# A change to a kernel

A Trainium2 kernel in Tile for eight cores. Each change is traced through the code before it is run; then its result is given, and at the end why.

## The inputs

From the reference program:

~~~python
kernel_name = 'mk_decoder_postln_d1_seqx_r8_105677'
~~~

The reference program's inputs, by name, type and shape, before any split over the cores:

~~~text
x: bfloat16 [32, 128, 128]
ctx_1024: bfloat16 [32, 128, 128]
L0_attn_wq: bfloat16 [16, 128, 8]
L0_attn_bq: bfloat16 [16, 1, 8]
L0_attn_wk: bfloat16 [16, 128, 8]
L0_attn_bk: bfloat16 [16, 1, 8]
L0_attn_wv: bfloat16 [16, 128, 8]
L0_attn_bv: bfloat16 [16, 1, 8]
L0_attn_wo: bfloat16 [128, 128]
L0_attn_bo: bfloat16 [128]
L0_xattn_Wk: bfloat16 [8, 8]
L0_xattn_Wq: bfloat16 [8, 8]
L0_xattn_Wv: bfloat16 [8, 8]
L0_xattn_Wo: bfloat16 [128, 128]
L0_ffn_W1: bfloat16 [512, 128]
L0_ffn_b1: bfloat16 [512]
L0_ffn_W2: bfloat16 [128, 512]
L0_ffn_b2: bfloat16 [128]
~~~

## The kernel

This version passes the check below. Lines that stand in the diff are not repeated here, as marked.

~~~python
import numpy as np
import ml_dtypes
from concourse import mybir
import concourse.bass as bass
from concourse.libnrt import PhysicalAddress, get_dma_mask_from_physical, logical_to_physical_core_id
BF = mybir.dt.bfloat16
F32 = mybir.dt.float32
F16 = mybir.dt.float16
ACT = mybir.ActivationFunctionType
ALU = mybir.AluOpType
AX = mybir.AxisListType
SQ8 = float(1.0 / np.sqrt(8.0))
EPS = 1e-5
def input_shard_spec():
    s = ("core_a", "core_b", "hbm")
    return {"x": (s, None, None), "ctx_1024": (s, None, None)}
def _consts():
    p = np.arange(128)
    ident = np.eye(128, dtype=np.float32)
    blk = ((p[:, None] // 8) == (p[None, :] // 8)).astype(np.float32)
    mask4 = (((p[:, None] // 8) % 4) == np.arange(4)[None, :]).astype(np.float32)
    cb = np.concatenate([ident, blk], axis=1).astype(ml_dtypes.bfloat16)
    cf = np.concatenate([ident, mask4], axis=1).astype(np.float32)
    return cb, cf
def kernel(tc, ins, outs):
    nc = tc.nc
    x, ctx = ins["x"], ins["ctx_1024"]
    out = outs[0]
    cb_np, cf_np = _consts()
    cb_d = nc.inline_tensor(cb_np, name="cb_tab")
    cf_d = nc.inline_tensor(cf_np, name="cf_tab")
    from contextlib import ExitStack
    es = ExitStack()
    cst = es.enter_context(tc.sbuf_pool(name="cst", bufs=1))
    wk2 = es.enter_context(tc.sbuf_pool(name="wk2", bufs=2))
    wk4 = es.enter_context(tc.sbuf_pool(name="wk4", bufs=4))
    ps_s = es.enter_context(tc.psum_pool(name="ps_s", bufs=3))
    ps_m = es.enter_context(tc.psum_pool(name="ps_m", bufs=1))
    def T(shape, dt, name):
        return cst.tile(shape, dt, name=name)
    x_sb = T([128, 4, 128], BF, "x_sb")
    ctx_sb = T([128, 4, 128], BF, "ctx_sb")
    blk_sb = T([128, 128], BF, "blk_sb")
    idf_sb = T([128, 128], F32, "idf_sb")
    mask4 = T([128, 4], F32, "mask4")
    wq_sb = T([128, 16, 8], BF, "wq_sb")
    wk_sb = T([128, 16, 8], BF, "wk_sb")
    wv_sb = T([128, 16, 8], BF, "wv_sb")
    bv_sb = T([128, 128], BF, "bv_sb")
    wo_sb = T([128, 128], BF, "wo_sb")
    xwo_sb = T([128, 128], BF, "xwo_sb")
    xw8 = T([8, 3, 8], BF, "xw8")
    w1_sb = T([128, 4, 128], BF, "w1_sb")
    b1_sb = T([128, 4], BF, "b1_sb")
    w2_sb = T([128, 512], BF, "w2_sb")
    b2_sb = T([128, 128], BF, "b2_sb")
    rows = T([128, 3, 128], BF, "rows")
    E0 = T([128, 512], BF, "E0")
    idb_t = T([128, 128], BF, "idb")
    idb = idb_t[:]
    idf = idf_sb[:]
    blk = blk_sb[:]
    PE_, ACT_, DVE_, POOL_, SP_ = (mybir.EngineType.PE, mybir.EngineType.Activation, mybir.EngineType.DVE,
                                   mybir.EngineType.Pool, mybir.EngineType.SP)
    def psb(shape, dt, name):
        return ps_s.tile(shape, dt, name=name, tag="s")
# ... lines 67 to 74 stand in the diff
    nc.sync.dma_start(wq_sb[:], ins["L0_attn_wq"][:, :, :].rearrange("h d e -> d h e"))
    nc.sync.dma_start(wk_sb[:], ins["L0_attn_wk"][:, :, :].rearrange("h d e -> d h e"))
    for i, nm in enumerate(("L0_attn_bq", "L0_attn_bk")):
        nc.sync.dma_start(rows[0:1, i, :], ins[nm][:, :, :].rearrange("h o e -> o (h e)"))
    nc.sync.dma_start(x_sb[:, 1:4, :], xr[:, 1:4, :])
    nc.sync.dma_start(wv_sb[:], ins["L0_attn_wv"][:, :, :].rearrange("h d e -> d h e"))
# ... lines 81 to 90 stand in the diff
    nc.sync.dma_start(w2_sb[:], ins["L0_ffn_W2"][:, :])
    nc.sync.dma_start(idf_sb[:], cf_d[:, 0:128])
    nc.sync.dma_start(b1_sb[:], ins["L0_ffn_b1"][:].rearrange("(c p) -> p c", p=128))
    nc.sync.dma_start(b2_sb[:], ins["L0_ffn_b2"][:].partition_broadcast(128))
    warm = T([128, 1], F32, "warm")
    nc.vector.memset(warm[:], 0.0)
    nc.vector.memset(E0[:], 0.0)
    nc.vector.memset(E0[0:1, 0:384], 1.0)
    wdump = T([128, 1], F32, "wdump")
    nc.scalar.activation(wdump[:], warm[:], ACT.Exp)
    nc.gpsimd.memset(idb, 0.0)
    nc.gpsimd.affine_select(out=idb, in_=idb, compare_op=ALU.not_equal, fill=1.0, base=0,
                            pattern=[[-1, 128]], channel_multiplier=1)
    nhalf = T([128, 4], F32, "nhalf")
    nc.gpsimd.memset(nhalf[:], -0.5)
    eps4 = T([128, 4], F32, "eps4")
    nc.gpsimd.memset(eps4[:], EPS)
    V9 = T([128, 4, 16, 9], BF, "V9")
# ... lines 109 to 116 stand in the diff
    nc.gpsimd.memset(neg[:], -1536.0)
    c1536 = T([128, 1], F32, "c1536")
    nc.gpsimd.memset(c1536[:], 1536.0)
    c0255 = T([128, 2], F32, "c0255")
    nc.gpsimd.memset(c0255[:, 0:1], 0.0)
    nc.gpsimd.memset(c0255[:, 1:2], 255.0)
    wq2 = wq_sb[:].rearrange("p h e -> p (h e)")
    wk2_ = wk_sb[:].rearrange("p h e -> p (h e)")
# ... lines 125 to 131 stand in the diff
    ub = psb([128, 128], F32, "ub")
    uc = psb([128, 2, 512], F32, "uc")
    def filler(t, n, w=512):
        for _ in range(n):
            nc.tensor.matmul(t[:, 0:w], E0[:, 384:512], E0[:, 0:w], start=True, stop=True)
# ... lines 137 to 146 stand in the diff
    nc.tensor.matmul(ub[:], wk2_, xT[:, b0], start=True, stop=False)
    nc.tensor.matmul(ub[:], rows[:, 1, :], E0[:, b0], start=False, stop=True)
    def qmask(o, src):
        nc.vector.tensor_tensor(o, src.unsqueeze(1).to_broadcast([128, 4, 128]),
                                mask4[:].unsqueeze(2).to_broadcast([128, 4, 128]), ALU.mult)
    qmask(Qm[:, :, b0], ua[:])
    nc.scalar.activation(KT[:, b0], ub[:], ACT.Copy)
    for b in range(1, 4):
        nc.tensor.transpose(bfv(1, 0, 384)[:, 128 * (b - 1):128 * b], x_sb[:, b, :], idb)
    nc.vector.tensor_copy(xT[:, b13], bfv(1, 0, 384))
    KKm = T([128, 4, 512], BF, "KKm")
    x1 = T([128, 4, 128], BF, "x1")
    x1T = T([128, 4, 128], BF, "x1T")
    x2 = T([128, 4, 128], F32, "x2")
    stat = T([128, 2, 4], F32, "stat")
    wo2T = T([128, 128], BF, "wo2T")
    PT, units, On, OT, Ysb, rd, mv, rs = {}, {}, {}, {}, {}, {}, {}, {}
    def S(k):
# ... lines 165 to 172 stand in the diff
                nc.tensor.matmul(t[:, g % 2], KT[r, bs], Qm[r, :, bs], start=True, stop=True, tile_position=(32 * g, 0))
        else:
            for j in range(4):
                for g in (2 * u, 2 * u + 1):
                    r = slice(32 * g, 32 * g + 32)
                    nc.tensor.matmul(t[:, g % 2, j, :], KKm[r, j, bs], x1T[r, n - 4, :], start=True, stop=True,
                                     tile_position=(32 * g, 0))
    def Ex(k):
        n, u = k // 2, k % 2
        if u == 0:
# ... lines 183 to 221 stand in the diff
        sts[n] = wk2.tile([128, 6], F32, name="st", tag="st")
        nc.vector.bn_stats(sts[n][:], Yv[n])
    def bna(n):
# ... lines 225 to 234 stand in the diff
        else:
            eng = nc.gpsimd if n < 7 else nc.vector
            eng.tensor_scalar(x2[:, n - 4, :], Yv[n], mv[n][:, 0:1], rs[n][:, 0:1], ALU.subtract, ALU.mult)
    def mmx(n):
        mms[n] = wk2.tile([128, 2], F32, name="mm", tag="mm")
        nc.vector.tensor_reduce(mms[n][:, 0:1], Yv[n], AX.X, ALU.max)
        nc.vector.tensor_reduce(mms[n][:, 1:2], Yv[n], AX.X, ALU.min)
# ... lines 242 to 263 stand in the diff
    def v_side():
        nc.vector.tensor_tensor(V9[:, :, :, 0:8], M[1][:].rearrange("p (b h e) -> p b h e", b=4, e=8),
                                bv_sb[:].rearrange("p (h e) -> p h e", e=8).unsqueeze(1).to_broadcast([128, 4, 16, 8]),
                                ALU.add)
    def wo_side():
        nc.tensor.transpose(bfv(0, 0, 128), wo_sb[:], idb)
        nc.vector.tensor_copy(woT[:], bfv(0, 0, 128))
    cT = T([128, 512], BF, "cT")
    w8 = T([8, 3, 16, 8], BF, "w8")
    id8 = T([8, 16, 8], BF, "id8")
    BDM2 = T([128, 2, 128], BF, "BDM2")
    BDM, BDv = BDM2[:, 0, :], BDM2[:, 1, :]
    KKT = T([128, 512], BF, "KKT")
    xwoT = T([128, 128], BF, "xwoT")
    r2 = lambda ap: ap.rearrange("p h e -> p (h e)")
# ... lines 279 to 287 stand in the diff
    def c_side1():
        for b in range(4):
            nc.tensor.transpose(bfv(1, 0, 512)[:, 128 * b:128 * b + 128], ctx_sb[:, b, :], idb)
# ... lines 291 to 311 stand in the diff
    sw = T([128, 2], F32, "sw")
    isw = T([128, 2], F32, "isw")
# ... lines 314 to 363 stand in the diff
    c_side_pool()
    for n in range(0, 8):
        Ex(2 * n)
# ... lines 367 to 465 stand in the diff
        nc.vector.reciprocal(inv[:], s[:])
        return g, s, inv
    def scal2(g, s, inv, k):
        z = T([128, 1], F32, f"z{k}")
        nc.vector.tensor_scalar(z[:], g[:, 1:2], inv[:, 0:1], -255.0, ALU.mult, ALU.mult)
        l16 = T([128, 1], F16, f"l16{k}")
        nc.vector.tensor_scalar(l16[:], z[:], -255.0, 1536.0, ALU.max, ALU.add)
        lo = T([128, 2], F32, f"lo{k}")
        nc.vector.scalar_tensor_tensor(lo[:], l16[:].to_broadcast([128, 2]), 1536.0, c0255[:], ALU.min, ALU.add)
        return lo
    def scal3(s, k):
# ... lines 477 to 503 stand in the diff
    xa = T([128, 512], F16, "xa")
    xq = T([128, 512], F16, "xq")
# ... lines 506 to 546 stand in the diff
    for p_ in range(2):
        nc.scalar.activation(ha[:, 2 * p_:2 * p_ + 2, 256:512], h[:, 2 * p_:2 * p_ + 2, 256:512], ACT.Identity,
                             bias=c1536[:, 0:1], scale=inv[:, 0:1])
    nc.vector.tensor_scalar(ha[:, :, 0:256], h[:, :, 0:256], inv[:, 0:1], 1536.0, ALU.mult, ALU.add)
    lo = scal2(g, s_, inv, 1)
    sx = scal3(s_, 1)
    y = [T([128, 2, 128], BF, f"y{j}") for j in range(2)]
    for j in range(2):
        cs = slice(256 * j, 256 * j + 256)
        if j == 0:
            nc.vector.tensor_scalar(hq[:, :, cs], ha[:, :, cs], lo[:, 0:1], lo[:, 1:2], ALU.max, ALU.min)
        else:
            for p_ in range(2):
                nc.vector.tensor_scalar(hq[:, 2 * p_:2 * p_ + 2, cs], ha[:, 2 * p_:2 * p_ + 2, cs], lo[:, 0:1], lo[:, 1:2],
                                        ALU.max, ALU.min)
        for i in range(2):
            t = 2 * j + i
            for c in range(4):
                nc.tensor.matmul(ops[j][:, i, :], hq[:, c, 128 * t:128 * t + 128], w2T[:, c, :], start=False, stop=(c == 3 and i == 1))
    eps1 = eps4[:, 0:1]
    pre = T([128, 4, 128], F32, "pre")
    mv3 = T([128, 4, 2], F32, "mv3")
    sd3 = T([128, 4], F32, "sd3")
    rs3 = T([128, 4], F32, "rs3")
    def ln3_a(j):
        for i in range(2):
            t = 2 * j + i
            nc.vector.scalar_tensor_tensor(pre[:, t, :], ops[j][:, i, :], sx[:, 0:1], x2b[:, t, :], ALU.mult, ALU.add)
        st = [wk4.tile([128, 6], F32, name="st3", tag="st3") for _ in range(2)]
        for i in range(2):
            nc.vector.bn_stats(st[i][:], pre[:, 2 * j + i, :])
        for i in range(2):
            nc.vector.bn_aggr(mv3[:, 2 * j + i, :], st[i][:])
        nc.scalar.activation(sd3[:, 2 * j:2 * j + 2], mv3[:, 2 * j:2 * j + 2, 1], ACT.Sqrt, bias=eps1)
    def ln3_b(j):
        nc.vector.reciprocal(rs3[:, 2 * j:2 * j + 2], sd3[:, 2 * j:2 * j + 2])
        for i in range(2):
# ... lines 584 to 595 stand in the diff
            r = arm.logical % 8
            phys = [logical_to_physical_core_id(arm.logical - r + i, 0) for i in range(8)]
            root = PhysicalAddress.from_phys(phys[0])
            masks = [get_dma_mask_from_physical(p, phys[0]) for p in phys]
            mask = masks[r]
            if r == 0:
                cc.wait_entry_barrier(synchronizes=[a[:] for a in ally])
            for j in range(2):
                if r:
                    cc.remote_dma(ally[j][:, r, :], y[j][:].rearrange("p i d -> p (i d)"), remote_sem=cc.sems[j],
                                  pid=root.pnc, routing_id=root.rid, dma_engine_mask=mask)
                else:
                    cc.wait_inc(cc.sems[j], sum(m.bit_count() for m in masks[1:]), acquire=[ally[j][:]])
    for j in range(2):
        nc.sync.dma_start(orr[:, 0, 256 * j:256 * j + 256], y[j][:].rearrange("p i d -> p (i d)"))
        nc.sync.dma_start(orr[:, 1:8, 256 * j:256 * j + 256], ally[j][:, 1:8, :])
    ms.__exit__(None, None, None)
    es.close()
~~~

## The check

Each version is built for the chip and then run in the instruction-level simulator with its race detector on. The run must end, and the outputs must be finite and agree with the reference within bounds. A version can fail by a data race, a semaphore race, a deadlock, NaN or inf, wrong values, a read of memory that it has not written, or a refusal by the build. The simulator fills memory that was never written with NaN and refuses most reads of bytes that still belong to an earlier tile. Tile gives a tile its slot at its first write; tiles of one tag take their slots in the order in which the code first writes them, while other ready work may be reordered; a deadlock over slots is found when the kernel is built.

## Change 1, to the kernel above

~~~diff
--- before.py
+++ after.py
@@ -67,8 +67,10 @@
     M = [ps_m.tile([128, 512], F32, name=f"M{i}") for i in range(2)]
     def bfv(i, lo, n):
         return M[i][:, lo:lo + n // 2].bitcast(BF)
-    ms = tc.manual_schedule(engines={PE_, ACT_, DVE_, POOL_, SP_})
+    ms = tc.manual_schedule(engines={PE_, ACT_, DVE_})
     ms.__enter__()
+    ms2 = tc.manual_schedule(engines={POOL_, SP_})
+    ms2.__enter__()
     nc.vector.memset(rows[:], 0.0)
     xr = x[:, :, :].rearrange("b t d -> t b d")
     nc.sync.dma_start(x_sb[:, 0:1, :], xr[:, 0:1, :])
@@ -81,10 +83,10 @@
     nc.sync.dma_start(bv_sb[:], ins["L0_attn_bv"][:, :, :].rearrange("h o e -> (h o e)").partition_broadcast(128))
     nc.sync.dma_start(wo_sb[:], ins["L0_attn_wo"][:, :])
     nc.sync.dma_start(rows[0:1, 2, :], ins["L0_attn_bo"][:].unsqueeze(0))
-    nc.sync.dma_start(ctx_sb[:], ctx[:, :, :].rearrange("b t d -> t b d"))
     nc.sync.dma_start(xw8[:, 0, :], ins["L0_xattn_Wk"][:, :])
     nc.sync.dma_start(xw8[:, 1, :], ins["L0_xattn_Wq"][:, :])
     nc.sync.dma_start(xw8[:, 2, :], ins["L0_xattn_Wv"][:, :])
+    nc.sync.dma_start(ctx_sb[:], ctx[:, :, :].rearrange("b t d -> t b d"))
     nc.sync.dma_start(blk_sb[:], cb_d[:, 128:256])
     nc.sync.dma_start(xwo_sb[:], ins["L0_xattn_Wo"][:, :])
     nc.sync.dma_start(w1_sb[:], ins["L0_ffn_W1"][:, :].rearrange("(c p) d -> p c d", p=128))
@@ -109,8 +111,7 @@
     C9 = T([128, 4, 16, 9], BF, "C9")
     nc.gpsimd.memset(V9[:, :, :, 8:9], 1.0)
     nc.gpsimd.memset(C9[:, :, :, 8:9], 1.0)
-    r255 = T([1, 128], F32, "r255")
-    nc.gpsimd.memset(r255[:], 1.0 / 255.0)
+    ally = [T([128, 8, 256], BF, f"ally{j}") for j in range(2)]
     r127 = T([2, 128], F32, "r127")
     nc.gpsimd.memset(r127[:], 1.0 / 127.0)
     neg = T([128, 512], F16, "neg")
@@ -125,7 +126,7 @@
     wv2 = wv_sb[:].rearrange("p h e -> p (h e)")
     xT = T([128, 512], BF, "xT")
     Qm = T([128, 4, 512], BF, "Qm")
-    QT = T([128, 384], BF, "QT")
+    QT = T([128, 256], BF, "QT")
     KT = T([128, 512], BF, "KT")
     woT = T([128, 128], BF, "woT")
     ua = psb([128, 128], F32, "ua")
@@ -137,10 +138,12 @@
     filler(uc[:, 0, :], 5)
     b0 = slice(0, 128)
     b1 = slice(128, 256)
+    mask4b = T([128, 4], BF, "mask4b")
     b13 = slice(128, 512)
     nc.tensor.transpose(bfv(0, 0, 128), x_sb[:, 0, :], idb)
     nc.vector.tensor_copy(xT[:, b0], bfv(0, 0, 128))
     nc.vector.tensor_reduce(mask4[:], idb.rearrange("p (g j e) -> p j g e", g=4, j=4), AX.XY, ALU.add)
+    nc.vector.tensor_copy(mask4b[:], mask4[:])
     filler(uc[:, 0, :], 2)
     nc.tensor.matmul(ua[:], wq2, xT[:, b0], start=True, stop=False)
     nc.tensor.matmul(ua[:], rows[:, 0, :], E0[:, b0], start=False, stop=True)
@@ -165,8 +168,6 @@
         n, u = k // 2, k % 2
         t = units[k] = psb([128, 2, 4, 128], F32, "sc")
         bs = slice(128 * (n % 4), 128 * (n % 4) + 128)
-        if k >= 2 and k % 2 == 0:
-            filler(t[:, 0].rearrange("p j q -> p (j q)"), 1)
         if n < 4:
             for g in (2 * u, 2 * u + 1):
                 r = slice(32 * g, 32 * g + 32)
@@ -183,39 +184,43 @@
             PT[n] = wk2.tile([128, 2, 8, 128], BF, name="PT", tag="PT")
         nc.scalar.activation(PT[n][:, u].rearrange("p h q -> p (h q)"),
                              units[k][:].rearrange("p a h q -> p (a h q)"), ACT.Exp, scale=SQ8)
-    def AV(n):
+    def AV(n, hs=range(16)):
         Vn = V9 if n < 4 else C9
-        for h in range(16):
-            nc.tensor.matmul(M[n % 2][:, 9 * h:9 * h + 9], PT[n][:, h // 8, h % 8, :], Vn[:, n % 4, h, :],
+        for h in hs:
+            nc.tensor.matmul(M[0][:, 9 * h:9 * h + 9], PT[n][:, h // 8, h % 8, :], Vn[:, n % 4, h, :],
                              start=True, stop=True)
+    O = M[0][:, 0:144].rearrange("p (h e) -> p h e", e=9)
+    rdall = T([128, 8, 16], F32, "rdall")
     def recip(n):
-        O = M[n % 2][:, 0:144].rearrange("p (h e) -> p h e", e=9)
-        rd[n] = wk2.tile([128, 16], F32, name="rd", tag="rd")
-        nc.vector.reciprocal(rd[n][:], O[:, :, 8])
+        nc.vector.reciprocal(rdall[:, n, :], O[:, :, 8])
     def omul(n):
-        O = M[n % 2][:, 0:144].rearrange("p (h e) -> p h e", e=9)
         On[n] = wk2.tile([128, 16, 8], BF, name="On", tag="On")
-        nc.vector.tensor_tensor(On[n][:], O[:, :, 0:8], rd[n][:].unsqueeze(2).to_broadcast([128, 16, 8]), ALU.mult)
+        nc.vector.tensor_tensor(On[n][:], O[:, :, 0:8], rdall[:, n, :].unsqueeze(2).to_broadcast([128, 16, 8]), ALU.mult)
     def OTt(n):
-        nc.tensor.transpose(bfv(n % 2, 144, 128), On[n][:].rearrange("p h e -> p (h e)"), idb)
+        nc.tensor.transpose(bfv(0, 144, 128), On[n][:].rearrange("p h e -> p (h e)"), idb)
     def OTc(n):
         OT[n] = wk2.tile([128, 128], BF, name="OT", tag="OT")
-        nc.vector.tensor_copy(OT[n][:], bfv(n % 2, 144, 128))
+        nc.vector.tensor_copy(OT[n][:], bfv(0, 144, 128))
+    def Yp(n):
+        return M[1][:, 128 * (n % 2):128 * (n % 2) + 128]
     def WO(n):
-        Y = M[n % 2][:, 208:336]
+        Y = Yp(n)
         if n < 4:
             nc.tensor.matmul(Y, E0[:, 0:128], rows[:, 2, :], start=True, stop=False)
             nc.tensor.matmul(Y, xT[:, 128 * n:128 * n + 128], idb, start=False, stop=False)
             nc.tensor.matmul(Y, OT[n][:], woT[:], start=False, stop=True)
+        elif n < 7:
+            nc.tensor.matmul(Y, OT[n][:], wo2T[:], start=True, stop=True)
         else:
-            nc.tensor.matmul(Y, OT[n][:], wo2T[:], start=True, stop=True)
+            nc.tensor.matmul(Y, x1T[:, n - 4, :], idb, start=True, stop=False)
+            nc.tensor.matmul(Y, OT[n][:], wo2T[:], start=False, stop=True)
     Yv = {}
     def yadd(n):
-        if n < 4:
-            Yv[n] = M[n % 2][:, 208:336]
+        if n < 4 or n == 7:
+            Yv[n] = Yp(n)
         else:
             Ysb[n] = wk2.tile([128, 128], F32, name="Ysb", tag="Ysb")
-            nc.vector.tensor_tensor(Ysb[n][:], M[n % 2][:, 208:336], x1[:, n - 4, :], ALU.add)
+            nc.vector.tensor_tensor(Ysb[n][:], Yp(n), x1[:, n - 4, :], ALU.add)
             Yv[n] = Ysb[n][:]
     sts, ves, mms = {}, {}, {}
     def bns(n):
@@ -225,10 +230,8 @@
         mv[n] = wk2.tile([128, 2], F32, name="mv", tag="mv")
         nc.vector.bn_aggr(mv[n][:], sts[n][:])
     def vep(n):
-        ve = wk2.tile([128, 1], F32, name="ve", tag="ve")
-        nc.vector.tensor_scalar(ve[:], mv[n][:, 1:2], EPS, None, ALU.add)
         rs[n] = wk2.tile([128, 1], F32, name="rs", tag="rs")
-        nc.gpsimd.tensor_tensor(rs[n][:], ve[:], nhalf[:, 0:1], ALU.pow)
+        nc.gpsimd.tensor_scalar(rs[n][:], mv[n][:, 1:2], EPS, -0.5, ALU.add, ALU.pow)
     def lnorm(n):
         if n < 4:
             nc.vector.tensor_scalar(x1[:, n, :], Yv[n], mv[n][:, 0:1], rs[n][:, 0:1], ALU.subtract, ALU.mult)
@@ -242,22 +245,22 @@
     def stt(n):
         nc.vector.tensor_scalar(stat[:, :, n - 4], mms[n][:], mv[n][:, 0:1], rs[n][:, 0:1], ALU.subtract, ALU.mult)
     def xTt(n):
-        nc.tensor.transpose(bfv(n % 2, 336, 128), x1[:, n, :], idb)
+        nc.tensor.transpose(bfv(1, 256, 128), x1[:, n, :], idb)
     def xTc(n):
-        nc.vector.tensor_copy(x1T[:, n, :], bfv(n % 2, 336, 128))
+        nc.vector.tensor_copy(x1T[:, n, :], bfv(1, 256, 128))
     def rest_qk():
+        nc.tensor.matmul(M[1][:, 0:384], wk2_, xT[:, b13], start=True, stop=False)
+        nc.tensor.matmul(M[1][:, 0:384], rows[:, 1, :], E0[:, 0:384], start=False, stop=True)
         nc.tensor.matmul(M[0][:, 0:384], wq2, xT[:, b13], start=True, stop=False)
         nc.tensor.matmul(M[0][:, 0:384], rows[:, 0, :], E0[:, 0:384], start=False, stop=True)
-        nc.tensor.matmul(M[1][:, 0:384], wk2_, xT[:, b13], start=True, stop=False)
-        nc.tensor.matmul(M[1][:, 0:384], rows[:, 1, :], E0[:, 0:384], start=False, stop=True)
+        nc.vector.tensor_copy(KT[:, b13], M[1][:, 0:384])
         qmask(Qm[:, :, b1], M[0][:, 0:128])
-        nc.vector.tensor_copy(KT[:, b13], M[1][:, 0:384])
     def q_side():
-        nc.vector.tensor_copy(QT[:, 0:256], M[0][:, 128:384])
+        nc.vector.tensor_copy(QT[:], M[0][:, 128:384])
     def q_mask(b):
-        for j in range(4):
-            nc.gpsimd.tensor_scalar(Qm[:, j, 128 * b:128 * b + 128], QT[:, 128 * b - 256:128 * b - 128],
-                                    mask4[:, j:j + 1], 0.0, ALU.mult, ALU.add)
+        nc.vector.tensor_tensor(Qm[:, :, 128 * b:128 * b + 128],
+                                QT[:, 128 * b - 256:128 * b - 128].unsqueeze(1).to_broadcast([128, 4, 128]),
+                                mask4b[:].unsqueeze(2).to_broadcast([128, 4, 128]), ALU.mult)
     def v_side_pe():
         for b in range(4):
             nc.tensor.matmul(M[1][:, 128 * b:128 * b + 128], xT[:, 128 * b:128 * b + 128], wv2, start=True, stop=True)
@@ -279,9 +282,10 @@
     bc = lambda ap, n: ap.unsqueeze(1).to_broadcast([8, n, 8])
     def c_side_pool():
         nc.gpsimd.tensor_copy(id8[:], bc(idb[0:8, 0:8], 16))
-    def w8_pool():
+        nc.gpsimd.memset(ally[0][:].bitcast(F32), 0.0)
         for i in range(3):
             nc.gpsimd.tensor_copy(w8[:, i], bc(xw8[:, i, :], 16))
+        nc.gpsimd.memset(ally[1][:].bitcast(F32), 0.0)
     def c9_pool():
         for b in range(4):
             nc.gpsimd.tensor_copy(C9[:, b, :, 0:8], ctx_sb[:, b, :].rearrange("p (h e) -> p h e", e=8))
@@ -291,21 +295,25 @@
         nc.tensor.matmul(M[1][:, 256:384], r2(w8[:, 0]), r2(w8[:, 1]), start=True, stop=True)
         nc.tensor.matmul(M[1][:, 384:512], r2(id8[:]), r2(w8[:, 2]), start=True, stop=True)
     def c_side1b():
-        nc.vector.tensor_copy(cT[:], bfv(1, 0, 512))
         nc.vector.tensor_tensor(BDM2[:], M[1][:, 256:512].rearrange("p (i c) -> p i c", i=2),
                                 blk.unsqueeze(1).to_broadcast([128, 2, 128]), ALU.mult)
-    def c_side2():
-        nc.tensor.matmul(M[1][:], BDM, cT[:], start=True, stop=True)
-    def c_side2b():
-        nc.vector.tensor_copy(KKT[:], M[1][:])
-    def c_side3(j):
-        nc.vector.tensor_scalar(KKm[:, j, :], KKT[:], mask4[:, j:j + 1], None, ALU.mult)
+        nc.vector.tensor_copy(cT[:], bfv(1, 0, 512))
+    def KK(i):
+        nc.tensor.matmul(M[0][:, 256:512], BDM, cT[:, 256 * i:256 * i + 256], start=True, stop=True)
+    def KKc(i):
+        nc.vector.tensor_copy(KKT[:, 256 * i:256 * i + 256], M[0][:, 256:512])
+    def KKmask(eng, i, j):
+        c = slice(256 * i, 256 * i + 256)
+        if eng is nc.vector:
+            eng.tensor_scalar(KKm[:, j, c], KKT[:, c], mask4[:, j:j + 1], None, ALU.mult)
+        else:
+            eng.tensor_scalar(KKm[:, j, c], KKT[:, c], mask4[:, j:j + 1], 0.0, ALU.mult, ALU.add)
     def xwo_1():
-        nc.tensor.transpose(bfv(0, 0, 128), xwo_sb[:], idb)
-        nc.vector.tensor_copy(xwoT[:], bfv(0, 0, 128))
+        nc.tensor.transpose(bfv(0, 256, 128), xwo_sb[:], idb)
+        nc.vector.tensor_copy(xwoT[:], bfv(0, 256, 128))
     def xwo_2():
-        nc.tensor.matmul(M[0][:, 0:128], BDv, xwoT[:], start=True, stop=True)
-        nc.vector.tensor_copy(wo2T[:], M[0][:, 0:128])
+        nc.tensor.matmul(M[0][:, 384:512], BDv, xwoT[:], start=True, stop=True)
+        nc.vector.tensor_copy(wo2T[:], M[0][:, 384:512])
     wm = T([128, 2], F32, "wm")
     wmm = T([2, 1], F32, "wmm")
     wmd = T([2, 2], F32, "wmd")
@@ -314,50 +322,25 @@
     b1f = T([128, 4], F32, "b1f")
     wsrc = (w1_sb[:].rearrange("p c d -> p (c d)"), w2_sb[:])
     wqa = [T([128, 512], F16, f"wqa{i}") for i in range(2)]
-    wqq = [T([128, 512], BF, f"wqq{i}") for i in range(2)]
     wqT = [T([128, 4, 128], BF, f"wqT{i}") for i in range(2)]
     def wq_max(i):
         nc.vector.tensor_reduce(wm[:, i:i + 1], wsrc[i], AX.X, ALU.max, apply_absolute_value=True)
+    sel2 = T([2, 2, 128], F32, "sel2")
+    def sel_pool():
+        for i in range(2):
+            nc.gpsimd.tensor_scalar(sel2[:, i, :], idf[0:2, i:i + 1].to_broadcast([2, 128]), 1.0 / 255.0, 0.0,
+                                    ALU.mult, ALU.add)
     def wq_s1():
-        nc.tensor.transpose(M[1][0:2, 384:512], wm[:], idf)
-        nc.vector.tensor_reduce(wmm[:], M[1][0:2, 384:512], AX.X, ALU.max)
+        nc.tensor.transpose(M[0][0:2, 256:384], wm[:], idf)
+        nc.vector.tensor_reduce(wmm[:], M[0][0:2, 256:384], AX.X, ALU.max)
         nc.vector.tensor_scalar(wmd[:], idf[0:2, 0:2], wmm[:, 0:1], None, ALU.mult)
     def wq_s2():
         nc.tensor.matmul(M[0][:, 400:402], r127[:], wmd[:], start=True, stop=True)
         nc.vector.tensor_scalar(sw[:], M[0][:, 400:402], 1e-8, None, ALU.max)
         nc.vector.reciprocal(isw[:], sw[:])
-    def wq_a(i):
-        nc.gpsimd.tensor_scalar(wqa[i][:], wsrc[i], isw[:, i:i + 1], 1536.0, ALU.mult, ALU.add)
-    def wq_b(i):
-        nc.vector.tensor_scalar(wqa[i][:], wqa[i][:], 1536.0 + 127.0, 1536.0 - 127.0, ALU.min, ALU.max)
-    def wq_c(i):
-        nc.gpsimd.tensor_scalar(wqq[i][:], wqa[i][:], -1536.0, 1.0, ALU.add, ALU.mult)
-    def wq_t(i):
-        for c in range(4):
-            nc.tensor.transpose(bfv(i, 0, 512)[:, 128 * c:128 * c + 128], wqq[i][:, 128 * c:128 * c + 128], idb)
-        nc.vector.tensor_copy(wqT[i][:].rearrange("p c d -> p (c d)"), bfv(i, 0, 512))
     def b1cast():
         nc.vector.tensor_copy(b1f[:], b1_sb[:])
-    def wqb_c(i):
-        wq_b(i)
-        wq_c(i)
-    side_a = {
-        0: [v_side_pe, q_side, lambda: q_mask(2), v_side, wo_side, w8_pool, lambda: q_mask(3)],
-        1: [c_side1, c_side1b],
-        2: [lambda: c_side3(2), lambda: c_side3(3)],
-        3: [xwo_1],
-        4: [lambda: wq_max(0)],
-        5: [lambda: wq_max(1), wq_s1],
-        6: [wq_s2],
-    }
-    side_b = {
-        0: [],
-        1: [c_side2, c_side2b, lambda: c_side3(0), lambda: c_side3(1)],
-        2: [c9_pool],
-        3: [xwo_2, b1cast],
-        6: [lambda: wq_a(0), lambda: wq_a(1)],
-        7: [lambda: wq_b(0), lambda: wq_b(1)],
-    }
+    V_, P_ = nc.vector, nc.gpsimd
     S(0)
     S(1)
     rest_qk()
@@ -367,99 +350,155 @@
         Ex(2 * n + 1)
         pa, pb, pc = n - 1, n - 2, n - 3
         A, B, C = pa >= 0, pb >= 0, 0 <= pc < 4
-        if A:
-            AV(pa)
-        if B:
-            yadd(pb)
         if C:
             xTt(pc)
             xTc(pc)
+        if n == 0:
+            v_side_pe()
+        if A and not (0 <= n - 3):
+            AV(pa)
+        if n < 7:
+            if n in (0, 1):
+                filler(M[0][:, 0:512] if n == 0 else M[1][:, 0:512], 0)
+            S(2 * n + 2)
+        if A and 0 <= n - 3:
+            AV(pa)
+        if n == 0:
+            v_side()
+            q_side()
+            wo_side()
+            q_mask(2)
         if B:
+            yadd(pb)
             bns(pb)
+            bna(pb)
+            vep(pb)
         if A:
             recip(pa)
-        if B:
-            bna(pb)
-        if A:
             omul(pa)
-        if B:
-            vep(pb)
-        if n < 7:
-            S(2 * n + 2)
-            S(2 * n + 3)
+        if n == 1:
+            c_side1()
+            c_side1b()
+        if n == 2:
+            KKc(0)
+            KKmask(P_, 0, 0)
+            KKmask(P_, 0, 1)
         if B and pb >= 4:
             mmx(pb)
-        for f in side_a.get(n, ()):
-            f()
+        if n == 7:
+            x2T_ps = psb([128, 2, 512], F32, "x2T_ps")
+            wT_ps = x2T_ps[:, 1, :].bitcast(BF).rearrange("p (i c d) -> p i c d", i=2, c=4)
+            def x2t(b):
+                nc.tensor.transpose(x2T_ps[:, 0, 128 * b:128 * b + 128], x2[:, b, :], idf)
+            for i, src in ((0, w1_sb[:].rearrange("p c d -> p (c d)")), (1, w2_sb[:])):
+                for c in range(4):
+                    nc.tensor.transpose(wT_ps[:, i, c, :], src[:, 128 * c:128 * c + 128], idb)
         if A:
             OTt(pa)
             OTc(pa)
+        if n < 7:
+            S(2 * n + 3)
+        if A:
             WO(pa)
+        if n == 1:
+            KK(0)
+            q_mask(3)
+        if n == 2:
+            KKmask(V_, 0, 2)
+            KKmask(V_, 0, 3)
         if B:
             lnorm(pb)
             if pb >= 4:
                 stt(pb)
-        for f in side_b.get(n, ()):
-            f()
-    def pm(shape, dt, name):
-        return psb(shape, dt, name)
-    x2T_ps = psb([128, 2, 512], F32, "x2T_ps")
-    def x2t(b):
-        nc.tensor.transpose(x2T_ps[:, 0, 128 * b:128 * b + 128], x2[:, b, :], idf)
-    AV(7)
+        if n == 2:
+            KK(1)
+        if n == 3:
+            KKc(1)
+            for j in range(4):
+                KKmask(P_, 1, j)
+            sel_pool()
+        if n == 4:
+            xwo_1()
+            xwo_2()
+            b1cast()
+            c9_pool()
+            wq_max(0)
+        if n == 5:
+            wq_max(1)
+        if n == 6:
+            wq_s1()
+        if n == 7:
+            wq_s2()
+            x2t(0)
+            AV(7, range(8))
+    def wq_a(i):
+        nc.scalar.activation(wqa[i][:], wT_ps[:, i].rearrange("p c d -> p (c d)"), ACT.Identity, bias=c1536[:, 0:1],
+                             scale=isw[:, i:i + 1])
+    def wq_b(i):
+        nc.vector.tensor_scalar(wqa[i][:], wqa[i][:], 1536.0 + 127.0, 1536.0 - 127.0, ALU.min, ALU.max)
+    def wq_c(i):
+        nc.vector.tensor_scalar(wqT[i][:].rearrange("p c d -> p (c d)"), wqa[i][:], -1536.0, None, ALU.add)
+    wq_a(0)
+    wq_a(1)
+    gd = T([128, 1], F32, "gd")
+    nc.scalar.activation(gd[:], warm[:], ACT.Gelu)
+    AV(7, range(8, 16))
     yadd(6)
     bns(6)
+    bna(6)
+    vep(6)
     recip(7)
-    bna(6)
     omul(7)
-    vep(6)
     mmx(6)
-    x2t(0)
     OTt(7)
+    x2t(1)
     OTc(7)
     WO(7)
-    x2t(1)
+    wq_b(0)
     lnorm(6)
-    stt(6)
     yadd(7)
     bns(7)
     bna(7)
     vep(7)
+    stt(6)
+    mmx(7)
     st_e = T([128, 2], F32, "st_e")
     nc.vector.tensor_reduce(st_e[:, 0:1], stat[:, 0, 0:3], AX.X, ALU.max)
     nc.vector.tensor_reduce(st_e[:, 1:2], stat[:, 1, 0:3], AX.X, ALU.min)
-    mmx(7)
+    nst = T([128, 1], F32, "nst")
+    nc.vector.tensor_scalar(nst[:], st_e[:, 1:2], -1.0, None, ALU.mult)
     stt(7)
     st1 = T([128, 2], F32, "st1")
     nc.vector.tensor_tensor(st1[:, 0:1], stat[:, 0, 3:4], st_e[:, 0:1], ALU.max)
-    nc.vector.tensor_tensor(st1[:, 1:2], stat[:, 1, 3:4], st_e[:, 1:2], ALU.min)
-    nidf = T([128, 128], F32, "nidf")
-    nc.gpsimd.tensor_scalar(nidf[:], idf, -1.0, 0.0, ALU.mult, ALU.add)
-    gd = T([128, 1], F32, "gd")
-    nc.scalar.activation(gd[:], warm[:], ACT.Gelu)
+    nc.vector.scalar_tensor_tensor(st1[:, 1:2], stat[:, 1, 3:4], -1.0, nst[:], ALU.mult, ALU.max)
+    x2t(2)
+    hus = []
+    w1T, w2T = wqT
+    hps = [None] * 4
+    wq_c(0)
+    hu = psb([128, 2, 512], F32, "h_ps")
+    hus.append(hu)
+    filler(hu[:, 0, :], 4)
     def xmine(st2, k):
-        t_ps = M[k][0:1, 0:256].rearrange("p (i q) -> p i q", i=2)
-        nc.tensor.matmul(t_ps[:, 0, :], st2[:, 0:1], idf, start=True, stop=True)
-        nc.tensor.matmul(t_ps[:, 1, :], st2[:, 1:2], nidf[:], start=True, stop=True)
-        mine = T([1, 2], F32, f"gmine{k}")
+        t_ps = M[0][0:2, 256:384]
+        nc.tensor.matmul(t_ps, st2[:], idf, start=True, stop=True)
+        mine = T([2, 1], F32, f"gmine{k}")
         nc.vector.tensor_reduce(mine[:], t_ps, AX.X, ALU.max)
         return mine
     mine1 = xmine(st1, 0)
-    lnorm(7)
-    x2t(2)
-    x2t(3)
-    ms.__exit__(None, None, None)
+    ms2.__exit__(None, None, None)
     def xsend(mine, k):
-        every = T([1, 8, 2], F32, f"gevery{k}")
+        every = T([2, 8, 1], F32, f"gevery{k}")
         with tc.collective(replica_groups=[list(range(8))], shared_outs=[every[:]], sems=1) as cc:
             inc = cc.remote_dma_broadcast_einops(every[:], mine[:], remote_sem=cc.sems[0], repeat="R p f -> S p R f")
             cc.wait_inc(cc.sems[0], inc, acquire=[every[:]])
         return every
     def scal1(every, k):
-        g_ps = M[k][:, 256:272]
-        nc.tensor.matmul(g_ps, r255[:], every[:].rearrange("p r s -> p (r s)"), start=True, stop=True)
+        g_ps = M[0][:, 400:416]
+        for i in range(2):
+            nc.tensor.matmul(g_ps[:, 8 * i:8 * i + 8], sel2[:, i, :], every[:].rearrange("p r s -> p (r s)"), start=True, stop=True)
         g = T([128, 2], F32, f"g{k}")
-        nc.vector.tensor_reduce(g[:], g_ps.rearrange("p (r s) -> p s r", s=2), AX.X, ALU.max)
+        nc.vector.tensor_reduce(g[:], g_ps.rearrange("p (s r) -> p s r", s=2), AX.X, ALU.max)
         s = T([128, 1], F32, f"s{k}")
         nc.vector.tensor_scalar(s[:], g[:, 0:1], g[:, 1:2], 1e-8, ALU.add, ALU.max)
         inv = T([128, 1], F32, f"inv{k}")
@@ -477,27 +516,20 @@
         sx = T([128, 1], F32, f"sx{k}")
         nc.vector.tensor_scalar(sx[:], s[:], sw[:, k:k + 1], None, ALU.mult)
         return sx
-    ms = tc.manual_schedule(engines={PE_, ACT_, DVE_})
-    ms.__enter__()
     every1 = xsend(mine1, 0)
+    lnorm(7)
+    x2t(3)
     xs = T([128, 4, 4, 32], F32, "xs")
     xsf = xs[:].rearrange("p t b q -> p (t b q)")
     nc.scalar.activation(xs[:].rearrange("p t b q -> p b q t"),
                          x2T_ps[:, 0, :].rearrange("p (b q t) -> p b q t", b=4, t=4), ACT.Copy)
-    wq_c = lambda i: nc.vector.tensor_scalar(wqq[i][:], wqa[i][:], -1536.0, None, ALU.add)
-    wq_c(0)
-    wq_t_ps = psb([128, 2, 1024], BF, "wq_t_ps")
-    for i in range(2):
-        if i == 1:
-            wq_c(1)
-        for c in range(4):
-            nc.tensor.transpose(wq_t_ps[:, i, 128 * c:128 * c + 128], wqq[i][:, 128 * c:128 * c + 128], idb)
-        nc.vector.tensor_copy(wqT[i][:].rearrange("p c d -> p (c d)"), wq_t_ps[:, i, 0:512])
-    w1T, w2T = wqT
-    hps = [None] * 4
     for c in range(2):
-        if c == 0:
-            hu = psb([128, 2, 512], F32, "h_ps")
+        hps[c] = hu[:, c % 2, :]
+        nc.tensor.matmul(hps[c], w1T[:, c, :], neg[:], start=True, stop=False)
+    wq_b(1)
+    wq_c(1)
+    hu = psb([128, 2, 512], F32, "h_ps")
+    for c in range(2, 4):
         hps[c] = hu[:, c % 2, :]
         nc.tensor.matmul(hps[c], w1T[:, c, :], neg[:], start=True, stop=False)
     g, s_, inv = scal1(every1, 0)
@@ -506,41 +538,36 @@
     nc.scalar.activation(xa[:, 256:512], xsf[:, 256:512], ACT.Identity, bias=c1536[:, 0:1], scale=inv[:, 0:1])
     lo = scal2(g, s_, inv, 0)
     nc.vector.tensor_scalar(xa[:, 0:256], xsf[:, 0:256], inv[:, 0:1], 1536.0, ALU.mult, ALU.add)
-    sx = scal3(s_, 0)
     for i in range(2):
         nc.vector.tensor_scalar(xq[:, 256 * i:256 * i + 256], xa[:, 256 * i:256 * i + 256], lo[:, 0:1], lo[:, 1:2], ALU.max, ALU.min)
+    sx = scal3(s_, 0)
     h = T([128, 4, 512], BF, "h")
-    junk = T([128, 512], BF, "junk")
+    junk = T([128, 8, 512], BF, "junk")
     hm = T([128, 2, 4], F32, "hm")
-    for c in range(2):
-        nc.tensor.matmul(hps[c], w1T[:, c, :], xq[:], start=False, stop=True)
-    for c in range(2, 4):
-        if c == 2:
-            hu = psb([128, 2, 512], F32, "h_ps")
-        hps[c] = hu[:, c % 2, :]
-        nc.tensor.matmul(hps[c], w1T[:, c, :], neg[:], start=True, stop=False)
+    for c in range(4):
         nc.tensor.matmul(hps[c], w1T[:, c, :], xq[:], start=False, stop=True)
     st_h = T([128, 2], F32, "st_h")
     for c in range(4):
         nc.scalar.activation(h[:, c, :], hps[c], ACT.Gelu, bias=b1f[:, c:c + 1], scale=sx[:, 0:1])
-        nc.vector.tensor_scalar(junk[:], h[:, c, :], 1.0, -3e38, ALU.mult, ALU.max, accum_out=hm[:, 0, c:c + 1])
-        nc.vector.tensor_scalar(junk[:], h[:, c, :], 1.0, 3e38, ALU.mult, ALU.min, accum_out=hm[:, 1, c:c + 1])
-    nc.vector.tensor_reduce(st_h[:, 0:1], hm[:, 0, :], AX.X, ALU.max)
-    nc.vector.tensor_reduce(st_h[:, 1:2], hm[:, 1, :], AX.X, ALU.min)
+        nc.vector.tensor_scalar(junk[:, 2 * c, :], h[:, c, :], 1.0, -3e38, ALU.mult, ALU.max, accum_out=hm[:, 0, c:c + 1])
+        nc.vector.tensor_scalar(junk[:, 2 * c + 1, :], h[:, c, :], -1.0, -3e38, ALU.mult, ALU.max, accum_out=hm[:, 1, c:c + 1])
+    nc.vector.tensor_reduce(st_h[:], hm[:], AX.X, ALU.max)
     gs = T([128, 1], F32, "gs")
     nc.scalar.activation(gs[:], c1536[:], ACT.Sqrt)
-    mine2 = xmine(st_h, 1)
-    every2 = xsend(mine2, 1)
     xp_ps = psb([128, 4, 128], F32, "xp_ps")
     for t in range(4):
         nc.tensor.transpose(xp_ps[:, t, :], xsf[:, 128 * t:128 * t + 128], idf)
-    x2b = T([128, 4, 128], F32, "x2b")
-    nc.vector.tensor_tensor(x2b[:], xp_ps[:], b2_sb[:].unsqueeze(1).to_broadcast([128, 4, 128]), ALU.add)
     ops = [psb([128, 2, 128], F32, "o_ps") for _ in range(2)]
-    for j in range(2):
+    def o_neg(j):
         for c in range(4):
             nc.tensor.matmul(ops[j][:], neg[:, 0:128], w2T[:, c, :].unsqueeze(1).to_broadcast([128, 2, 128]),
                              start=(c == 0), stop=False)
+    o_neg(0)
+    mine2 = xmine(st_h, 1)
+    every2 = xsend(mine2, 1)
+    x2b = T([128, 4, 128], F32, "x2b")
+    nc.vector.tensor_tensor(x2b[:], xp_ps[:], b2_sb[:].unsqueeze(1).to_broadcast([128, 4, 128]), ALU.add)
+    o_neg(1)
     g, s_, inv = scal1(every2, 1)
     ha = T([128, 4, 512], F16, "ha")
     hq = T([128, 4, 512], F16, "hq")
@@ -584,12 +611,9 @@
             t = 2 * j + i
             nc.vector.tensor_scalar(y[j][:, i, :], pre[:, t, :], mv3[:, t, 0:1], rs3[:, t:t + 1], ALU.subtract, ALU.mult)
     ln3_a(0)
+    ln3_b(0)
     ln3_a(1)
-    ln3_b(0)
     ln3_b(1)
-    ally = [T([128, 8, 256], BF, f"ally{j}") for j in range(2)]
-    for j in range(2):
-        nc.gpsimd.memset(ally[j][:], 0.0)
     orr = out[:, :, :].rearrange("(r b) q d -> r (b q d)", r=8).rearrange("r (p t d) -> p r (t d)", p=128, t=4)
     with tc.collective(replica_groups=[list(range(8))], shared_outs=[a[:] for a in ally], sems=2) as cc:
         for arm in tc.SwitchCoreId([POOL_], n=128):
~~~

### Trace

1. The diff, hunk by hunk.
 - One manual schedule over five engines becomes two: `ms` (PE, ACT, DVE) and `ms2` (Pool, SP). The ctx DMA moves three places later.
 - `r255` goes. `ally` is allocated early. `QT` shrinks to 256 columns. `mask4b` (BF) is new. The filler in `S` goes.
 - `AV`, `recip`, `omul` and `OT` use only `M[0]`. `WO` uses `M[1]` by parity. `xTt` uses `M[1]` 256:320. `rdall` replaces the tag "rd". `vep` becomes one Pool instruction.
 - `KK` works in halves in `M[0]` 256:512. `xwo` and `wq_s1` move into `M[0]`.
 - Weights are transposed first (`wT_ps`, bank 1 of `x2T_ps`) and quantised after.
 - `xmine` yields [2,1], `every` is [2,8,1], and `sel2` selects rows.
 - The order of h_ps, xp_ps and o_ps in tag "s" changes. `junk` has eight rows. The ln3 calls are reordered.

2. Schedule contexts. `ms` is entered, then `ms2`; `ms2.__exit__` comes after `mine1`, and `ms` closes at the existing last exit. That is properly nested, and the engine sets are disjoint. Pool and SP are free before the first `xsend`, as in the old text. What the builder does with two live schedules is not printed.

3. Slots of tag "s" (3 slots of two banks, plus M's two, makes 8 banks). First writes run: uc, ua, ub, sc0..sc15, x2T_ps, h_ps, h_ps, xp_ps, o_ps, o_ps.
 - S(0), S(1), S(2) follow uc, ua, ub.
 - In the loop S(2n+2) needs Ex(2n-1), and S(2n+3) needs Ex(2n). At n=3, S(8) follows Ex(5) and S(9) follows Ex(6); both are earlier in code.
 - At n=7 x2T_ps follows Ex(13), the first h_ps Ex(14), the second Ex(15).
 - xp_ps needs the readers of x2T_ps: both `wq_a` and the `xs` activation, all earlier. o_ps 0 needs Gelu 0 and 1; o_ps 1 needs Gelu 2 and 3.
 Could an in-order queue block on a later reader? Every release precedes its claimant in program order, so no cycle forms.

4. SBUF rotation with 2 buffers. PT[n] replaces PT[n-2], whose AV ran at loop n-1. mv[7] and rs[7] replace index 5, whose `lnorm(5)` and `stt(5)` are at n=7, before the tail. Ysb is used by 4, 5, 6; Ysb[6] waits for the Pool `lnorm(4)`, issued at n=6. `lnorm(7)`, moved past `xsend`, reads mv[7], rs[7] and M[1] 128:256; nothing between writes those columns. Closed.

5. M[0] columns. AV takes 0:144, OT 144:208, KK 256:512.
 - n=0: `qmask` reads 0:128 and `q_side` 128:384 before `wo_side` writes 0:64.
 - n=1: KK(0); n=2: KKc(0), then KK(1); n=3: KKc(1); n=4: xwo_1 at 256:320 and xwo_2 at 384:512; n=6: wq_s1 at 256:384; n=7: wq_s2 at 400:402.
 Each reader precedes the next writer. Does `start=True` of one product harm another? The Trainium skill's PSUM page says first_mm clears bits over the bank, not data, so harm needs an open group. The open groups in M[0] and M[1] (`rest_qk`, WO) are issued as adjacent matmuls, so none is cut.

6. M[1] columns. `v_side_pe` writes all 512 after `KT[:, b13]` is copied. `c_side1` at n=1 follows `v_side` at n=0, and `c_side1b` reads before WO(0). WO(pa) takes the parity opposite to the pb that is being normalised; at n=3, WO(2) writes 0:128 while Y(1) is at 128:256. `xTt` at 256:320 is outside both. Tile orders two engines in one bank.

7. Producers before first reads.
 - S(8) at n=3 reads `x1T[:, 0]`: xTc(0) stands at the top of n=3, ahead of `S(2 * n + 2)`. It reads KKm columns 0:128, all four j masked at n=2. S(12) at n=5 reads 256:384, masked at n=3. S(14) at n=6 reads x1T[3], written by xTc(3) at n=6.
 - Qm block 2 is masked at n=0 and read by S(4) at n=1; block 3 is masked at n=1 and read by S(6) at n=2. QT indices 0:128 and 128:256 fit 256.
 - C9 is filled at n=4, read by AV(4) at n=5. wo2T at n=4 serves WO(4) at n=5.
 - `w8` and `id8` are written in `c_side_pool`, before `c_side1`.
 - `mask4b` is copied right after the reduce. `sel2` is written at n=3 from idf, which its DMA fills.
 - `rdall[:, n, :]` is written by `recip` before `omul`.

8. WO(7). `matmul(Y, x1T[:, n - 4, :], idb, start=True...)` gives x1T[3] transposed, that is x1[3]; the second adds OT·wo2T. This equals the removed add, and `Yv[7]` is PSUM. Readers are DVE only: `eng = nc.gpsimd if n < 7 else nc.vector`, so Pool never touches PSUM. Closed.

9. `vep`: `tensor_scalar(rs, mv[:,1:2], EPS, -0.5, add, pow)` on Pool gives (var+EPS)^-0.5. Operands are SBUF fp32. Pow was already used by Pool in tensor_tensor form; whether the builder takes it here the Trainium skill does not say. Values match.

10. Weights. `x2T_ps[:, 1, :].bitcast(BF)` is 1024 elements = 2·4·128, one bank. Each transpose writes 128 contiguous bf16 slots at an even offset, so the PSUM page's two-slot warning does not bite. Scale per matrix is one value on all partitions, so transpose and quantise commute. ACT writes 1536+w·isw in F16, clamped at ±127, then minus 1536 into BF: exact integers. isw comes from `wq_s2` at n=7, before `wq_a`. wqa[i] is written before wq_b(i), and wq_c(i) before its wqT reader: wq_c(0) before the neg products, wq_c(1) before `o_neg`. ACT reads bank 1 while x2t writes bank 0.

11. Statistics. `xmine`: [128,2] against idf gives [2,128] in `M[0][0:2, 256:384]`; its max gives [2,1]. The sign is moved into the data: `st1[:,1]` = max(-min3, -min of the rest), and the second `junk` line uses -1.0 with max. `stt(6)` precedes both st_e reduces. `nidf` and `r255` have no reader left in the printed lines.

12. `scal1`. sel2[p,i,:] = idf[p,i]/255, so product i is row i over 255 in columns 8i..8i+8. The reduce uses "p (s r)", matching the layout. g[:,0] is max/255 and g[:,1] is -min/255, what `s` and `z` expect. The pattern `R p f -> S p R f` with p=2, f=1 fills [2,8,1]; the wait uses the returned `inc`. Both partitions of every are written by all eight cores.

13. `hps`. Each c has its own bank: c=0,1 in the first h_ps, c=2,3 in the second. The filler in hu bank 0 ends before the `start=True` neg product. Between neg and xq only M[0] and x2T_ps get other writes, so the bits stay set. The same holds for o_neg(0) and o_neg(1), each in its own slot, and for o_neg(0) also across the xmine product.

14. `ally`. Pool clears it as F32 ([128,8,128], zero bytes) long before the collective, which still lists it in `shared_outs` and in the entry barrier. Growth in SBUF is about 7 KiB from junk, less 2 KiB of wqq. ln3_b(0) needs only what ln3_a(0) writes.

15. Weighing. No definite fault was found. The riskiest new access is WO on parity halves of M[1] beside yadd, bns and lnorm; it closes with `M[1][:, 128 * (n % 2):128 * (n % 2) + 128]` and program order. What remains is builder behaviour: two live schedules, and pow in the Pool tensor_scalar. The forecast is a pass, with a build refusal the next likeliest.

Verdict before the run: it passes the check (chance of passing: 80 in 100).

### Result

The version was refused by the build.

~~~text
AssertionError: tensor_scalar on nc.gpsimd: op0=add and op1=pow must each be one of bypass, add, subtract, mult, max, min, is_equal, is_gt, is_ge, is_le, is_lt, the Pool engine's TENSOR_SCALAR op set (neuron-cc: NCC_IXCG966 "Instruction engine check failed (Pool)"; a bit-vector op pair is a Vector-engine-only form there, NCC_IBIR766). not_equal and the bit-vector ops run on nc.vector.tensor_scalar; divide, pow, mod and abs_max on neither engine's tensor_scalar
~~~

## Trying a fix

The message names `op0=add` and `op1=pow` of a Pool `tensor_scalar`. Only `vep` has that pair: the change fused the epsilon add and the `pow` by -0.5. `add` is in the printed op set, `pow` is not, and the message rules `pow` out on the Vector engine's `tensor_scalar` too. Step 9 left this open. The repair can give `pow` its accepted Pool `tensor_tensor` form with `nhalf`, and form var+EPS before it. Doing the add in a Pool `tensor_scalar` with `add` and `mult`, both in the printed op set, keeps the change's aim of leaving the Vector engine out of `vep`. The other printed Pool `tensor_scalar` calls use `mult`, `add` and `subtract`, so none repeats the slip.

~~~diff
--- before.py
+++ after.py
@@ -232,5 +232,7 @@
     def vep(n):
         rs[n] = wk2.tile([128, 1], F32, name="rs", tag="rs")
-        nc.gpsimd.tensor_scalar(rs[n][:], mv[n][:, 1:2], EPS, -0.5, ALU.add, ALU.pow)
+        ve = wk2.tile([128, 1], F32, name="ve", tag="ve")
+        nc.gpsimd.tensor_scalar(ve[:], mv[n][:, 1:2], EPS, 1.0, ALU.add, ALU.mult)
+        nc.gpsimd.tensor_tensor(rs[n][:], ve[:], nhalf[:, 0:1], ALU.pow)
     def lnorm(n):
         if n < 4:
~~~

The Pool `tensor_tensor` with `pow` is a form that the passing kernel already built, both ops of the `tensor_scalar` are in the printed op set, and multiplying by 1.0 changes no value. The tag "ve" has two slots, and each is freed by the `pow` two calls earlier on the same in-order Pool queue, so no slot cycle forms; the space is a few bytes per partition. The build stopped at this assertion, so the two live schedules, the [2,8,1] broadcast and the regrouped PSUM columns remain untested and carry most of the risk. Chance of passing: 77 in 100.

The patched version passed the check.

The pass confirms that `pow` in the Pool `tensor_scalar` was the fault and that nothing else in the change fails the check; the patched version was not run on a chip. The patch cures the fault for the check. It gives up the single-instruction `vep`: Pool now runs two dependent instructions and a small tile "ve" returns. The add stays off the Vector engine, as the change wanted. The printed code shows no other place to mend.

## Why change 1 failed

The rule comes from the message: both ops of a Pool `tensor_scalar` have to be in its listed set, and moving the fused line to `nc.vector` unchanged would be refused as well. Before the change, `pow` was protected by standing in a Pool `tensor_tensor` that read its exponent from `nhalf`, with the add of EPS in an instruction of its own.

On a chip. The build refuses this version, so no program exists and nothing reaches a chip.

The trace in hindsight. Step 9 went wrong. It took up the deciding line, noted that "Pow was already used by Pool in tensor_tensor form", left open whether the builder takes the new form, and ended on "Values match." Arithmetic equality was allowed to stand in for legality of the op on that instruction. Step 15 then said "No definite fault was found", though it named pow in the Pool `tensor_scalar` as a remaining risk and a refusal as next likeliest.

The printed code gave a hint but no proof: the passing `vep` spent a Vector add and a constant tile `nhalf` instead of using this form, and the other printed Pool `tensor_scalar` calls use only `subtract`, `mult` and `add`. Someone who knows the op set decides it from this line alone.

Step 14's space sum counts `junk` and `wqq` only, leaving out `rdall`, `sel2` and other small tiles; this does not touch the result. Step 1 has two slips that do not touch it either: `xwo_1` and `xwo_2` already used `M[0]` and only change columns (`wq_s1` alone moves there from `M[1]`), and the order of h_ps, xp_ps and o_ps in tag "s" stays the same, with `wq_t_ps` gone from between x2T_ps and the first h_ps. Step 13 names x2T_ps among the writes between the neg and xq products, but `x2t(3)` stands before the first neg product; its conclusion holds. Steps 2 to 8 and 10 to 13 reported no fault, and the patched version, which passes, leaves that code unchanged.

To carry over. When a change fuses two instructions into one `tensor_scalar`, check each ALU op against the set allowed for that instruction on that engine. Pow accepted in a Pool `tensor_tensor` does not make it legal in a `tensor_scalar`.
